# A change to a kernel

A Trainium2 kernel in raw Bass. Each change is traced through the code before it is run; then its result is given, and at the end why.

## The inputs

From the reference program:

~~~python
kernel_name = 'mk_adj_resnorm_d4_adj_r2_0bdf18'
~~~

The reference program's inputs, by name, type and shape:

~~~text
x: float32 [64, 128, 256]
adj: float32 [64, 128, 128]
nodemask: float32 [64, 128]
L0_gnn_W: float32 [256, 512]
L1_gnn_Wv: float32 [256, 256]
L1_gnn_bv: float32 [256]
L1_gnn_aw: float32 [512, 1]
L1_gnn_ab: float32 [1]
L1_gnn_Wk: float32 [3, 256, 256]
L1_gnn_bk: float32 [3, 256]
L2_gnn_Wqk: float32 [256, 512]
L2_gnn_Wv: float32 [256, 256]
L3_gnn_W_qk: float32 [128, 256]
L3_gnn_W_v: float32 [256, 256]
~~~

## The kernel

This version passes the check below. Parts that the changes do not touch are left out, as marked.

~~~python
from contextlib import ExitStack
import concourse.bass as bass
from concourse import mybir
F32 = mybir.dt.float32
F16 = mybir.dt.float16
ALU = mybir.AluOpType
ACT = mybir.ActivationFunctionType
AX_X = mybir.AxisListType.X
P = 128
G = 64
D = 256
C = D // P
ATT = 64
U = 8
QUAD = 4
SCALE = 64.0
PROD = SCALE * SCALE
DEG_EPS = 1e-6
ROW_EPS = 1e-12
LN_EPS = 1e-5
SLOPE = 0.2
N_LOADS = 12
BIAS_STEP = 7
PREP_ACT = 14
PREP_DVE = 27
QUEUE = 2
class Item:
    def __init__(self, index, pos):
        self.index, self.pos = index, pos
    def ring(self, depth):
        return self.pos % depth
    def count(self, back=0):
        return self.index + (1 - back)
class Step:
    def __init__(self, index, pos):
        self.index, self.pos = index, pos
    def item(self, offset):
        if isinstance(self.index, int) and not 0 <= self.index + offset < G:
            return None
        return Item(self.index + offset, (self.pos + offset) % U)
def run_steps(eng, lead, lag, body, first=1):
    first = max(first, -(-lag // U))
    last = (G - lead) // U
    for t in range(-lead, first * U):
        body(Step(t, t % U))
    with eng.Fori(first, last) as o:
        for v in range(U):
            body(Step(o * U + v, v))
    for t in range(last * U, G + lag):
        body(Step(t, t % U))
def wait(eng, sem, count):
    if isinstance(count, int) and count <= 0:
        return
    eng.wait_ge(sem, count)
def gnn_stack(nc, x_in, adj_in, mask_in, w0_in, wv1_in, bv1_in, aw1_in, ab1_in, wk1_in, bk1_in,
              wqk2_in, wv2_in, wqk3_in, wv3_in, out):
    with ExitStack() as ctx:
        def sb(name, shape, dt=F32):
            return ctx.enter_context(nc.sbuf_tensor(name, shape, dt))
        def sem(name):
            return ctx.enter_context(nc.semaphore(name))
# ... lines 62 to 76 left out
        score_c = sb("score_c", [P, 1])
        ident = sb("ident", [P, P])
        ident16 = sb("ident16", [P, P], F16)
# ... lines 80 to 82 left out
        def staged(words):
            a = used[0]
            used[0] += 2 * words
            assert used[0] <= G * 2 * P
            return stage[:, a:a + 2 * words].bitcast(F32)
# ... lines 88 to 98 left out
        def ring_of(layer, shape, dt=F32):
            size = 2 // (1 if dt == F32 else 2)
            for n in shape:
                size *= n
            at = taken[layer]
            taken[layer] += size
            flat = shared[:, at:at + size]
            flat = flat.bitcast(F32) if dt == F32 else flat
            names = "abc"[:len(shape)]
            sizes = dict(zip(names[1:], shape[1:]))
            return flat.rearrange(f"p ({' '.join(names)}) -> p {' '.join(names)}", **sizes)
# ... lines 110 to 128 left out
        lk = ring_of(1, [2, P])
# ... lines 130 to 132 left out
        rsum = sb("rsum", [P, 2, 1])
        rinv = sb("rinv", [P, 2, 1])
        tr = ring_of(1, [2, 2, P], F16)
        tr_t = ring_of(1, [2, 2, P], F16)
        yh = ring_of(1, [2, 2, D], F16)
        zh = ring_of(1, [2, 2, D], F16)
        hr = ring_of(1, [2, D])
# ... lines 140 to 145 left out
        pexp = ring_of(2, [2, P])[0:QUAD]
        psums = sb("psums", [QUAD, 2, 1])
        pinv = sb("pinv", [QUAD, 2, 1])
        prow = ring_of(2, [2, P])[0:QUAD]
# ... lines 150 to 152 left out
        bst = sb("bst", [P, 8, 6])
# ... lines 154 to 157 left out
        bank = [ctx.enter_context(nc.psum_tensor(f"bank{i}", [P, 512], F32)) for i in range(8)]
        bank16 = [b[:].bitcast(F16) for b in bank]
# ... lines 160 to 167 left out
        prep_dve = sem("prep_dve")
# ... lines 169 to 186 left out
        xwb_done = sem("xwb_done")
        xwa_done = sem("xwa_done")
        u_done = sem("u_done")
        lk_done = sem("lk_done")
# ... lines 191 to 193 left out
        rinv_done = sem("rinv_done")
        thi_done = sem("thi_done")
        tlo_done = sem("tlo_done")
        trt_done = sem("trt_done")
        tt_done = sem("tt_done")
        yhi_done = sem("yhi_done")
        ylo_done = sem("ylo_done")
        ty_done = sem("ty_done")
        zhi_done = sem("zhi_done")
        zlo_done = sem("zlo_done")
        tz_done = sem("tz_done")
        relu_done = sem("relu_done")
# ... lines 206 to 215 left out
        pexp_done = [None, None, sem("pexp_done2"), sem("pexp_done3")]
        pinv_done = [None, None, sem("pinv_done2"), sem("pinv_done3")]
        prow_done = [None, None, sem("prow_done2"), sem("prow_done3")]
# ... lines 219 to 221 left out
        res_done = [sem(f"res_done{n}") for n in range(4)]
        stats_done = [sem(f"stats_done{n}") for n in range(4)]
# ... lines 224 to 229 left out
        RES_LAG = [1, 1, 6, 6]
        NORM_LAG = [r + 6 for r in RES_LAG]
        block = ctx.enter_context(nc.Block())
        @block.sync
        def _(sp):
            def load(q, i):
                sp.dma_start(adj[:, bass.ds(q * QUAD, QUAD), :],
                             adj_in[bass.ds(q * QUAD, QUAD)].rearrange("g n m -> n g m"))\
                    .then_inc(a_loaded[i], 16)
                sp.dma_start(x[:, bass.ds(q * QUAD, QUAD), :],
                             x_in[bass.ds(q * QUAD, QUAD)].rearrange("g n d -> n g d"))\
                    .then_inc(x_loaded[i], 16)
            for i in range(QUEUE):
                load(i, i)
            with sp.Fori(1, G // QUAD // QUEUE) as r:
                for i in range(QUEUE):
                    sp.wait_ge(a_loaded[i], 16 * r)
                    sp.wait_ge(x_loaded[i], 16 * r)
                    load(r * QUEUE + i, i)
            with sp.Fori(0, G // 2) as h:
                sp.wait_ge(norm_done[3], 2 * h + 2)
                sp.dma_start(out[bass.ds(h * 2, 2)].rearrange("g n d -> n g d"),
                             x[:, bass.ds(h * 2, 2), :]).then_inc(stored, 16)
            sp.wait_ge(stored, 16 * (G // 2))
        @block.gpsimd
        def _(pool):
            nc.gpsimd.memset(ident[:], 0.0).then_inc(ident_ready, 1)
            nc.gpsimd.memset(ident16[:], 0.0).then_inc(ident_ready, 1)
            pool.wait_ge(ident_ready, 2)
            for m in (ident, ident16):
                nc.gpsimd.affine_select(out=m[:], in_=m[:], compare_op=ALU.not_equal, fill=1.0, base=0,
                                        pattern=[[-1, P]], channel_multiplier=1).then_inc(ident_ready, 1)
            nc.gpsimd.memset(minus_half[:], -0.5).then_inc(pool_ready, 1)
            pool.wait_ge(pool_ready, 1)
            nc.gpsimd.tensor_tensor(rstd[:, 0, :], minus_half[:], minus_half[:], ALU.mult).then_inc(pool_ready, 1)
            pool.wait_ge(pool_ready, 2)
            def inverse_root(n, g):
                if g is None or g.pos % QUAD != QUAD - 1:
                    return
                r = g.ring(8) // QUAD
                wait(pool, veps_done[n], g.count())
                if n and isinstance(g.index, int) and g.index < U:
                    pool.wait_ge(norm_done[n - 1], G)
                wait(pool, norm_done[n], g.count(8))
                nc.gpsimd.tensor_tensor(rstd[:, r, :], veps[:, r, :], minus_half[:], ALU.pow)\
                    .then_inc(rstd_done[n], QUAD)
            def step0(s):
                if g := s.item(3):
                    if g.pos % QUAD == 0:
                        pool.wait_ge(x_loaded[g.pos // QUAD], (g.index - g.pos) * 2 + 16)
                    wait(pool, tr0_done, g.count(2))
                    nc.gpsimd.tensor_copy(x_fixed[:, g.ring(2), :], x[:, g.index, :])\
                        .then_inc(x_fixed_done, 1)
                inverse_root(0, s.item(-RES_LAG[0] - 1))
            run_steps(pool, 3, RES_LAG[0] + 1, step0, first=2)
            for n in (1, 2, 3):
                def step(s, n=n):
                    if g := s.item(3):
                        wait(pool, hi_done[n], g.count())
                        wait(pool, (trx_done if n == 1 else ax_done if n == 2 else trx_done)[n], g.count(4))
                        nc.gpsimd.tensor_tensor(lo[:, g.ring(4), :], x[:, g.index, :], hi[:, g.ring(4), :],
                                                ALU.subtract).then_inc(lo_done[n], 1)
                    inverse_root(n, s.item(-RES_LAG[n] - 1))
                run_steps(pool, 3, RES_LAG[n] + 1, step, first=2)
        @block.scalar
        def _(act):
            act.dma_start(w0_nat, w0_in.rearrange("(c p) f -> p c f", p=P)).then_inc(w0_loaded, 16)
            act.dma_start(mask_nat[0:G, :], mask_in).then_inc(w0_loaded, 16)
            loads = [
                (rows[:, 0:2 * D], aw1_in.rearrange("(a n) -> a n", a=1)),
# ... lines 300 to 312 left out
            act.wait_ge(prep_pe, 1)
            nc.scalar.activation(w0[:, 0, :], bank[0][:], ACT.Copy).then_inc(prep_act, 1)
            nc.scalar.activation(w0[:, 1, :], bank[1][:], ACT.Copy).then_inc(prep_act, 1)
            nc.scalar.activation(mask_t[:], bank[7][:, 0:G], ACT.Copy).then_inc(prep_act, 1)
            act.wait_ge(prep_pe, 2)
            nc.scalar.activation(wqk2_t[:, 0:2, :].rearrange("p a d -> p (a d)"), bank[2][:], ACT.Copy)\
# ... lines 319 to 322 left out
            nc.scalar.activation(w3_f[:, :, 0:P], bank[5][:, 0:C * P].rearrange("p (c e) -> p c e", c=C),
                                 ACT.Copy).then_inc(prep_act, 1)
            nc.scalar.activation(w3_f[:, :, P:3 * P], bank[6][:].rearrange("p (c e) -> p c e", c=C),
                                 ACT.Copy).then_inc(prep_act, 1)
            act.wait_ge(prep_pe, 4)
            nc.scalar.activation(w2_f[:, :, 0:D], bank[4][:].rearrange("p (c e) -> p c e", c=C),
                                 ACT.Copy).then_inc(prep_act, 1)
            act.wait_ge(prep_pe, 5)
            nc.scalar.activation(bcast[:, 0:2 * D], bank[0][:], ACT.Copy).then_inc(prep_act, 1)
            nc.scalar.activation(bcast[:, 2 * D:4 * D], bank[1][:], ACT.Copy).then_inc(prep_act, 1)
            nc.scalar.activation(bsum[:, 3:4], bank[2][:, 0:1], ACT.Copy).then_inc(prep_act, 1)
            act.wait_ge(w_loaded, 16 * N_LOADS)
            nc.scalar.activation(w1[0][:, :, 0:3 * D], wk_f.rearrange("p c k f -> p c (k f)"), ACT.Copy,
                                 scale=SCALE).then_inc(prep_act, 1)
            act.wait_ge(prep_act, 8)
            nc.scalar.activation(w2[0][:], w2_f, ACT.Copy, scale=SCALE).then_inc(prep_act, 1)
            nc.scalar.activation(w3[0][:], w3_f, ACT.Copy, scale=SCALE).then_inc(prep_act, 1)
            act.wait_ge(prep_act, PREP_ACT)
            act.wait_ge(prep_dve, PREP_DVE)
            def step0(s):
                if g := s.item(2):
                    wait(act, tr0_done, g.count())
                    wait(act, ay_done, g.count(4))
                    nc.scalar.activation(xa[:, g.ring(4), :], bank[g.ring(2)][:, 0:D + P], ACT.Copy)\
                        .then_inc(xa_done, 1)
                    nc.scalar.activation(an_t[:, g.index, 0, :], bank[g.ring(2)][:, D:D + P], ACT.Copy)
                    nc.scalar.activation(am_t[:, g.index, 0, :], bank[g.ring(2)][:, D:D + P], ACT.Copy,
                                         scale=mask_t[:, bass.ds(g.index, 1)]).then_inc(ahi_done, 1)
                if g := s.item(0):
                    wait(act, xw0_done, g.count())
                    nc.scalar.activation(y0[:, g.ring(4), :], bank[2 + g.ring(4)][:, D:2 * D], ACT.Copy,
                                         scale=1.0 / SCALE).then_inc(y0_done, 1)
            run_steps(act, 2, 0, step0)
            def split_hi(n, g):
                wait(act, norm_done[n - 1], g.count())
                wait(act, (trx_done if n != 2 else ax_done)[n], g.count(4))
                if n > 1 and isinstance(g.index, int) and g.index < 4:
                    act.wait_ge((trx_done if n != 3 else ax_done)[n - 1], G)
                nc.scalar.activation(hi[:, g.ring(4), :], x[:, g.index, :], ACT.Copy).then_inc(hi_done[n], 1)
            def save_xt(n, g, last_reader, depth=8):
                wait(act, trx_done[n], g.count())
                wait(act, last_reader[n], g.count(depth))
                if n > 1 and isinstance(g.index, int) and g.index < depth:
                    act.wait_ge(last_reader[n - 1], G)
                nc.scalar.activation(xt[:, g.ring(8), :, :].rearrange("p c n -> p (c n)"),
                                     bank16[g.ring(2)][:, 0:4 * P], ACT.Copy).then_inc(xt_done[n], 1)
            def step1(s):
                if g := s.item(-1):
                    wait(act, tz_done, g.count())
                    wait(act, res_done[1], g.count(2))
                    nc.scalar.activation(hr[:, g.ring(2), :], bank[4 + g.ring(2)][:, 0:D], ACT.Relu,
                                         scale=1.0 / SCALE).then_inc(relu_done, 1)
                if g := s.item(3):
                    split_hi(1, g)
                if g := s.item(0):
                    wait(act, trt_done, g.count())
                    wait(act, tz_done, g.count(2))
                    nc.scalar.activation(tr_t[:, g.ring(2), :, :].rearrange("p h n -> p (h n)"),
                                         bank16[6 + g.ring(2)][:, 0:2 * P], ACT.Copy).then_inc(tt_done, 1)
                if g := s.item(2):
                    save_xt(1, g, xt_last)
                if g := s.item(0):
                    wait(act, ty_done, g.count())
                    nc.scalar.activation(zh[:, g.ring(2), 0, :], bank[4 + g.ring(2)][:, D:2 * D], ACT.Copy,
                                         scale=1.0 / SCALE).then_inc(zhi_done, 1)
                if g := s.item(1):
                    wait(act, lk_done, g.count())
                    wait(act, alpha_done, g.count(2))
                    nc.scalar.activation(ex[:, g.ring(2), :], lk[:, g.ring(2), :], ACT.Exp,
                                         scale=1.0 / PROD).then_inc(ex_done, 1)
                    wait(act, ty_done, g.count(2))
                    nc.scalar.activation(yh[:, g.ring(2), 0, :], bank[2 + g.ring(2)][:, 0:D], ACT.Copy,
                                         scale=1.0 / SCALE).then_inc(yhi_done, 1)
            run_steps(act, 3, 1, step1)
            def softmax_exp(n, g):
                r = g.ring(8) // QUAD
                wait(act, nmax_done[n], g.count())
                wait(act, pback[n], g.count(8))
                if n == 3 and isinstance(g.index, int) and g.index < U:
                    act.wait_ge(pback[2], G)
                nc.scalar.activation(pexp[:, r, :], bank[7][0:QUAD, 0:P], ACT.Exp, bias=nmax[:, r, :],
                                     accum_out=psums[:, r, :]).then_inc(pexp_done[n], QUAD)
            def step2(s):
                if g := s.item(3):
# ... lines 407 to 409 left out
                if g := s.item(1):
                    wait(act, qx_done[2], g.count())
                    wait(act, dot_done[2], g.count(2))
                    if isinstance(g.index, int) and g.index < 2:
                        act.wait_ge(res_done[1], G)
                    nc.scalar.activation(hr[:, g.ring(2), :], bank[2 + g.ring(2)][:, 0:D], ACT.Copy)\
                        .then_inc(q_saved[2], 1)
# ... lines 417 to 419 left out
            def step3(s):
# ... lines 421 to 424 left out
                if g := s.item(1):
# ... lines 426 to 429 left out
                    nc.scalar.activation(kh[:, g.ring(2), 0, :], bank[2 + g.ring(2)][:, ATT:2 * ATT], ACT.Copy,
                                         scale=1.0 / SCALE).then_inc(khi_done, 1)
                if (g := s.item(-1)) and g.pos % QUAD == QUAD - 1:
                    softmax_exp(3, g)
            run_steps(act, 3, 1, step3, first=2)
        @block.vector
        def _(dve):
            done = [0]
            def prep(ins):
                done[0] += 1
                ins.then_inc(prep_dve, 1)
                dve.wait_ge(prep_dve, done[0])
            v = nc.vector
            prep(v.memset(ones1[:], 1.0))
# ... lines 444 to 473 left out
            prep(v.scalar_tensor_tensor(out=w1[1][:, :, 0:3 * D], in0=wk_f.rearrange("p c k f -> p c (k f)"),
                                        scalar=SCALE, in1=w1[0][:, :, 0:3 * D], op0=ALU.mult, op1=ALU.subtract))
            prep(v.scalar_tensor_tensor(out=w2[1][:], in0=w2_f, scalar=SCALE, in1=w2[0][:],
                                        op0=ALU.mult, op1=ALU.subtract))
            prep(v.scalar_tensor_tensor(out=w3[1][:], in0=w3_f, scalar=SCALE, in1=w3[0][:],
                                        op0=ALU.mult, op1=ALU.subtract))
            assert done[0] == PREP_DVE, done
            def norm_tail(n, s):
                r_lag = RES_LAG[n]
                scale2 = 1.0 if n == 0 else PROD
                to = 1.0 / PROD if n < 3 else 1.0
                if g := s.item(-r_lag - 1):
                    dve.wait_ge(prep_dve, PREP_DVE)
                    wait(dve, stats_done[n], g.count())
                    v.bn_aggr(mv[:, g.ring(8) // QUAD, g.ring(QUAD), :], bst[:, g.ring(8), :])\
                        .then_inc(aggr_done[n], 1)
                    if g.pos % QUAD == QUAD - 1:
                        r = g.ring(8) // QUAD
                        wait(dve, aggr_done[n], g.count())
                        v.tensor_scalar(veps[:, r, :], mv[:, r, :, 1], scale2 * LN_EPS, to, ALU.add, ALU.mult)\
                            .then_inc(veps_done[n], QUAD)
                if g := s.item(-r_lag):
                    dve.wait_ge(prep_dve, PREP_DVE)
                    wait(dve, res_done[n], g.count())
                    v.bn_stats(bst[:, g.ring(8), :], x[:, g.index, :]).then_inc(stats_done[n], 1)
                if (g := s.item(-r_lag - 2)) and g.pos % QUAD == QUAD - 1:
                    r = g.ring(8) // QUAD
                    wait(dve, rstd_done[n], g.count())
                    v.scalar_tensor_tensor(out=nb[:, r, :], in0=mv[:, r, :, 0], scalar=-1.0,
                                           in1=rstd[:, r, :], op0=ALU.mult, op1=ALU.mult)\
                        .then_inc(nb_done[n], QUAD)
                if g := s.item(-NORM_LAG[n]):
                    r, k = g.ring(8) // QUAD, g.ring(QUAD)
                    wait(dve, nb_done[n], g.count(-(QUAD - 1 - k)))
                    v.tensor_scalar(x[:, g.index, :], x[:, g.index, :], rstd[:, r, k:k + 1],
                                    nb[:, r, k:k + 1], ALU.mult, ALU.add).then_inc(norm_done[n], 1)
            def step0(s):
                if g := s.item(-1):
                    wait(dve, ay_done, g.count())
                    v.scalar_tensor_tensor(out=x[:, g.index, :], in0=bank[2 + g.ring(4)][:, 0:D], scalar=0.0,
                                           in1=x[:, g.index, :], op0=ALU.max, op1=ALU.add)\
                        .then_inc(res_done[0], 1)
                norm_tail(0, s)
                if (g := s.item(4)) and g.pos % QUAD == 0:
                    r = g.pos // QUAD
                    cols = bass.ds(g.index, QUAD)
                    dve.wait_ge(a_loaded[r], (g.index - g.pos) * 2 + 16)
                    v.tensor_reduce(dg[:, r, :], adj[:, cols, :], AX_X, ALU.add).then_inc(deg_done, QUAD)
                    wait(dve, deg_done, g.count(1 - QUAD))
                    v.tensor_scalar(deg_m[:, cols], dg[:, r, :], DEG_EPS, None, ALU.max)\
                        .then_inc(degm_done, QUAD)
                    wait(dve, degm_done, g.count(1 - QUAD))
                    v.reciprocal(rdeg[:, r, :], deg_m[:, cols]).then_inc(rdeg_done, QUAD)
                if g := s.item(3):
                    r, k = g.pos // QUAD, g.pos % QUAD
                    wait(dve, rdeg_done, g.count(k + 1 - QUAD))
                    wait(dve, tr0_done, g.count(4))
                    v.tensor_scalar(an[:, g.ring(4), :], adj[:, g.index, :], rdeg[:, r, k:k + 1], SCALE,
                                    ALU.mult, ALU.mult).then_inc(an_done, 1)
                if g := s.item(2):
                    wait(dve, ahi_done, g.count())
                    a_t = bank[g.ring(2)][:, D:D + P]
                    v.tensor_tensor(an_t[:, g.index, 1, :], a_t, an_t[:, g.index, 0, :], ALU.subtract)
                    v.scalar_tensor_tensor(out=am_t[:, g.index, 1, :], in0=a_t,
                                           scalar=mask_t[:, bass.ds(g.index, 1)], in1=am_t[:, g.index, 0, :],
                                           op0=ALU.mult, op1=ALU.subtract).then_inc(alo_done, 1)
            run_steps(dve, 4, NORM_LAG[0], step0)
            def step1(s):
                if g := s.item(-1):
                    wait(dve, relu_done, g.count())
                    v.tensor_tensor(x[:, g.index, :], x[:, g.index, :], hr[:, g.ring(2), :], ALU.add)\
                        .then_inc(res_done[1], 1)
                norm_tail(1, s)
                if g := s.item(1):
                    xwb = bank[2 + g.ring(2)]
                    wait(dve, xwb_done, g.count())
                    v.tensor_scalar(u[:, g.ring(2), :], xwb[:, D + 2:D + 2 + P], xwb[:, D:D + 1],
                                    score_c[:, 0:1], ALU.add, ALU.add).then_inc(u_done, 1)
                    wait(dve, u_done, g.count())
                    v.scalar_tensor_tensor(out=lk[:, g.ring(2), :], in0=u[:, g.ring(2), :], scalar=SLOPE,
                                           in1=u[:, g.ring(2), :], op0=ALU.mult, op1=ALU.max)\
                        .then_inc(lk_done, 1)
                if g := s.item(0):
                    wait(dve, zhi_done, g.count())
                    v.scalar_tensor_tensor(out=zh[:, g.ring(2), 1, :], in0=bank[4 + g.ring(2)][:, D:2 * D],
                                           scalar=1.0 / SCALE, in1=zh[:, g.ring(2), 0, :],
                                           op0=ALU.mult, op1=ALU.subtract).then_inc(zlo_done, 1)
                if g := s.item(1):
                    r = g.ring(2)
                    wait(dve, ex_done, g.count())
                    v.scalar_tensor_tensor(out=alpha[:, r, :], in0=adj[:, g.index, :], scalar=1.0,
                                           in1=ex[:, r, :], op0=ALU.mult, op1=ALU.mult,
                                           accum_out=asum[:, r, :]).then_inc(alpha_done, 1)
                    wait(dve, yhi_done, g.count())
                    v.scalar_tensor_tensor(out=yh[:, r, 1, :], in0=bank[2 + r][:, 0:D], scalar=1.0 / SCALE,
                                           in1=yh[:, r, 0, :], op0=ALU.mult, op1=ALU.subtract)\
                        .then_inc(ylo_done, 1)
                    wait(dve, alpha_done, g.count())
                    v.tensor_scalar(rsum[:, r, :], asum[:, r, :], ROW_EPS, 1.0 / SCALE, ALU.add, ALU.mult)\
                        .then_inc(rsum_done, 1)
                    wait(dve, rsum_done, g.count())
                    v.reciprocal(rinv[:, r, :], rsum[:, r, :]).then_inc(rinv_done, 1)
                    wait(dve, rinv_done, g.count())
                    v.tensor_scalar(tr[:, r, 0, :], alpha[:, r, :], rinv[:, r, :], None, ALU.mult)\
                        .then_inc(thi_done, 1)
                    wait(dve, thi_done, g.count())
                    v.scalar_tensor_tensor(out=tr[:, r, 1, :], in0=alpha[:, r, :], scalar=rinv[:, r, :],
                                           in1=tr[:, r, 0, :], op0=ALU.mult, op1=ALU.subtract)\
                        .then_inc(tlo_done, 1)
            run_steps(dve, 1, NORM_LAG[1], step1)
            v.tensor_scalar(logit_d[:], deg_m[:], 1.0 / (8 * PROD * PROD), None, ALU.mult)\
                .then_inc(coef_done, 1)
            v.scalar_tensor_tensor(out=logit_c[:], in0=deg_m[:], scalar=1.0 / (16 * PROD * PROD),
                                   in1=mask_t[:], op0=ALU.mult, op1=ALU.mult).then_inc(coef_done, 1)
            dve.wait_ge(coef_done, 2)
            def gate_steps(n, width, s):
                if (g := s.item(-3)) and g.pos % QUAD == QUAD - 1:
                    r = g.ring(8) // QUAD
                    wait(dve, pback[n], g.count())
                    v.tensor_copy(pcol[:, r, :], bank[7][:, P:P + QUAD]).then_inc(pcol_done[n], QUAD)
                if g := s.item(-RES_LAG[n]):
                    r, k = g.ring(8) // QUAD, g.ring(QUAD)
                    wait(dve, v_done[n], g.count())
                    wait(dve, pcol_done[n], g.count(k + 1 - QUAD))
                    v.scalar_tensor_tensor(out=x[:, g.index, :], in0=bank[4 + g.ring(2)][:, 0:D],
                                           scalar=pcol[:, r, k:k + 1], in1=x[:, g.index, :],
                                           op0=ALU.mult, op1=ALU.add).then_inc(res_done[n], 1)
                norm_tail(n, s)
                if (g := s.item(-1)) and g.pos % QUAD == QUAD - 1:
                    r = g.ring(8) // QUAD
                    wait(dve, turned[n], g.count())
                    v.tensor_reduce(pmax[:, r, :], bank[7][0:QUAD, 0:P], AX_X, ALU.max)\
                        .then_inc(pmax_done[n], QUAD)
                    wait(dve, pmax_done[n], g.count())
                    v.tensor_scalar(nmax[:, r, :], pmax[:, r, :], -1.0, None, ALU.mult)\
                        .then_inc(nmax_done[n], QUAD)
                if n == 3 and (g := s.item(1)):
                    wait(dve, khi_done, g.count())
                    v.scalar_tensor_tensor(out=kh[:, g.ring(2), 1, :], in0=bank[2 + g.ring(2)][:, ATT:2 * ATT],
                                           scalar=1.0 / SCALE, in1=kh[:, g.ring(2), 0, :],
                                           op0=ALU.mult, op1=ALU.subtract).then_inc(klo_done, 1)
                if g := s.item(0):
                    r, k = g.ring(8) // QUAD, g.ring(QUAD)
                    wait(dve, ax_done[n], g.count())
                    wait(dve, q_saved[n], g.count())
                    v.scalar_tensor_tensor(out=junk[:, g.ring(2), 0:width],
                                           in0=bank[2 + g.ring(2)][:, D:D + width], scalar=1.0,
                                           in1=(hr if n == 2 else qs)[:, g.ring(2), :],
                                           op0=ALU.mult, op1=ALU.mult, accum_out=dots[:, r, k:k + 1])\
                        .then_inc(dot_done[n], 1)
                    if k == QUAD - 1:
                        wait(dve, dot_done[n], g.count())
                        v.tensor_tensor(logits[:, r, :], dots[:, r, :],
                                        (logit_c if n == 2 else logit_d)[:, bass.ds(g.index - k, QUAD)],
                                        ALU.mult).then_inc(logit_done[n], QUAD)
                if (g := s.item(-2)) and g.pos % QUAD == QUAD - 1:
                    r = g.ring(8) // QUAD
                    wait(dve, pexp_done[n], g.count())
                    v.reciprocal(pinv[:, r, :], psums[:, r, :]).then_inc(pinv_done[n], QUAD)
                    wait(dve, pinv_done[n], g.count())
                    v.tensor_scalar(prow[:, r, :], pexp[:, r, :], pinv[:, r, :], 1.0 / SCALE,
                                    ALU.mult, ALU.mult).then_inc(prow_done[n], QUAD)
            run_steps(dve, 0, NORM_LAG[2], lambda s: gate_steps(2, D, s))
            run_steps(dve, 1, NORM_LAG[3], lambda s: gate_steps(3, ATT, s))
        @block.tensor
        def _(pe):
            pe.wait_ge(ident_ready, 4)
            pe.wait_ge(w0_loaded, 32)
            for c in range(C):
                for half in range(2):
                    for o in range(2):
                        at = half * D + o * P
                        nc.tensor.transpose(bank[c][:, at:at + P],
                                            w0_nat[:, o, half * D + c * P:half * D + (c + 1) * P], ident[:])
            nc.tensor.transpose(bank[7][:, 0:G], mask_nat[0:G, :], ident[0:G, 0:G]).then_inc(prep_pe, 1)
            pe.wait_ge(w_loaded, 16 * N_LOADS)
            for a in range(4):
# ... lines 651 to 667 left out
            t.then_inc(prep_pe, 1)
            pe.wait_ge(prep_dve, BIAS_STEP)
            nc.tensor.matmul(bank[0][:], ones_row[:], rows[:, 0:2 * D], start=True, stop=True)
            nc.tensor.matmul(bank[1][:], ones_row[:], rows[:, 2 * D:4 * D], start=True, stop=True)
            nc.tensor.matmul(bank[2][:, 0:2], ones_row[:], rows[:, 4 * D:4 * D + 2], start=True, stop=True)\
                .then_inc(prep_pe, 1)
            pe.wait_ge(prep_act, 11)
            def split_product(dst, left, right, first, last=True):
                for n, (a, b) in enumerate(((0, 0), (0, 1), (1, 0))):
                    m = nc.tensor.matmul(dst, left(a), right(b), start=first and n == 0, stop=last and n == 2,
                                         skip_group_check=True)
                return m
            def step0(s):
                if g := s.item(2):
                    wait(pe, x_fixed_done, g.count())
                    wait(pe, an_done, g.count())
                    wait(pe, alo_done, g.count(2))
                    b = bank[g.ring(2)]
                    for c in range(C):
                        nc.tensor.transpose(b[:, c * P:(c + 1) * P], x_fixed[:, g.ring(2), c * P:(c + 1) * P],
                                            ident[:])
                    nc.tensor.transpose(b[:, D:D + P], an[:, g.ring(4), :], ident[:]).then_inc(tr0_done, 1)
                if g := s.item(1):
                    wait(pe, xa_done, g.count())
                    wait(pe, res_done[0], g.count(4))
                    for c in range(C):
                        m = nc.tensor.matmul(bank[2 + g.ring(4)][:], xa[:, g.ring(4), c * P:(c + 1) * P],
                                             w0[:, c, :], start=(c == 0), stop=False, skip_group_check=True)
                    m.then_inc(xw0_done, 1)
                if g := s.item(0):
                    wait(pe, y0_done, g.count())
                    nc.tensor.matmul(bank[2 + g.ring(4)][:, 0:D], xa[:, g.ring(4), D:D + P], y0[:, g.ring(4), :],
                                     start=False, stop=True, skip_group_check=True).then_inc(ay_done, 1)
            run_steps(pe, 2, 0, step0)
            def turn_x(n, g):
                wait(pe, lo_done[n], g.count())
                wait(pe, xt_done[n], g.count(2))
                for h, part in enumerate((hi, lo)):
                    for c in range(C):
                        at = (2 * h + c) * P
                        t = nc.tensor.transpose(bank16[g.ring(2)][:, at:at + P],
                                                part[:, g.ring(4), c * P:(c + 1) * P], ident16[:])
                t.then_inc(trx_done[n], 1)
            def times_x(dst, g, w, a, b, first):
                for c in range(C):
                    m = split_product(dst, lambda h: xt[:, g.ring(8), 2 * h + c, :],
                                      lambda h: w[h][:, c, a:b], first and c == 0, c == C - 1)
                return m
            def step1(s):
                if g := s.item(1):
                    b = bank[2 + g.ring(2)]
                    wait(pe, xt_done[1], g.count())
                    wait(pe, ylo_done, g.count(2))
                    times_x(b[:, 0:D + 2], g, w1, 2 * D, 3 * D + 2, True)
                    for c in range(C):
                        m = split_product(b[:, D + 2:D + 2 + P], lambda h: vj[h][:, c, :],
                                          lambda h: xt[:, g.ring(8), 2 * h + c, :], False, c == C - 1)
                    m.then_inc(xwb_done, 1)
                if g := s.item(0):
                    wait(pe, tlo_done, g.count())
                    wait(pe, tt_done, g.count(2))
                    for h in range(2):
                        t = nc.tensor.transpose(bank16[6 + g.ring(2)][:, h * P:(h + 1) * P],
                                                tr[:, g.ring(2), h, :], ident16[:])
                    t.then_inc(trt_done, 1)
                if g := s.item(2):
                    turn_x(1, g)
                if g := s.item(0):
                    wait(pe, tt_done, g.count())
                    wait(pe, ylo_done, g.count())
                    split_product(bank[4 + g.ring(2)][:, D:2 * D], lambda h: tr_t[:, g.ring(2), h, :],
                                  lambda h: yh[:, g.ring(2), h, :], False).then_inc(ty_done, 1)
                if g := s.item(1):
                    b = bank[4 + g.ring(2)]
                    wait(pe, relu_done, g.count(2))
                    times_x(b[:], g, w1, 0, 2 * D, True)
                    nc.tensor.matmul(b[:, 0:D], ones1[:], bias1[:], start=False, stop=False,
                                     skip_group_check=True).then_inc(xwa_done, 1)
                if g := s.item(0):
                    wait(pe, zlo_done, g.count())
                    split_product(bank[4 + g.ring(2)][:, 0:D], lambda h: tr_t[:, g.ring(2), h, :],
                                  lambda h: zh[:, g.ring(2), h, :], False).then_inc(tz_done, 1)
            pe.wait_ge(alo_done, G)
            pe.wait_ge(res_done[0], G)
            run_steps(pe, 2, 0, step1)
            def gate_steps(n, s):
                if g := s.item(0):
                    b = bank[2 + g.ring(2)]
                    wait(pe, q_saved[n], g.count())
                    if n == 2:
                        split_product(b[:, D:2 * D], lambda h: am_t[:, g.index, h, :],
                                      lambda h: (hi, lo)[h][:, g.ring(4), :], False).then_inc(ax_done[2], 1)
                    else:
                        wait(pe, klo_done, g.count())
                        split_product(b[:, D:D + ATT], lambda h: an_t[:, g.index, h, :],
                                      lambda h: kh[:, g.ring(2), h, :], False).then_inc(ax_done[3], 1)
                if g := s.item(2):
                    turn_x(n, g)
                if g := s.item(1):
                    wait(pe, xt_done[n], g.count())
                    wait(pe, dot_done[n], g.count(2))
                    width = D if n == 2 else 2 * ATT
                    times_x(bank[2 + g.ring(2)][:, 0:width], g, w2 if n == 2 else w3, 0, width, True)\
                        .then_inc(qx_done[n], 1)
                if (g := s.item(-1)) and g.pos % QUAD == QUAD - 1:
                    wait(pe, logit_done[n], g.count())
                    wait(pe, pcol_done[n], g.count(4))
                    nc.tensor.matmul(bank[7][0:QUAD, 0:P], logits[:, g.ring(8) // QUAD, :], ident[:],
                                     start=True, stop=True).then_inc(turned[n], QUAD)
                if (g := s.item(-2)) and g.pos % QUAD == QUAD - 1:
                    wait(pe, prow_done[n], g.count())
                    nc.tensor.matmul(bank[7][:, P:P + QUAD], prow[:, g.ring(8) // QUAD, :],
                                     ident[0:QUAD, 0:QUAD], start=True, stop=True).then_inc(pback[n], QUAD)
                if g := s.item(1 - RES_LAG[n]):
                    wait(pe, res_done[n], g.count(2))
                    a = D if n == 2 else P
                    times_x(bank[4 + g.ring(2)][:, 0:D], g, w2 if n == 2 else w3, a, a + D, True)\
                        .then_inc(v_done[n], 1)
            pe.wait_ge(xt_done[1], G)
            pe.wait_ge(ylo_done, G)
            pe.wait_ge(relu_done, G)
            pe.wait_ge(tt_done, G)
            run_steps(pe, 2, RES_LAG[2] - 1, lambda s: gate_steps(2, s))
            pe.wait_ge(xt_done[2], G)
            pe.wait_ge(dot_done[2], G)
            pe.wait_ge(res_done[2], G)
            pe.wait_ge(pcol_done[2], G)
            run_steps(pe, 2, RES_LAG[3] - 1, lambda s: gate_steps(3, s))
_INPUTS = ["x", "adj", "nodemask", "L0_gnn_W", "L1_gnn_Wv", "L1_gnn_bv", "L1_gnn_aw", "L1_gnn_ab",
           "L1_gnn_Wk", "L1_gnn_bk", "L2_gnn_Wqk", "L2_gnn_Wv", "L3_gnn_W_qk", "L3_gnn_W_v"]
def kernel(**inputs):
# ... lines 799 to 803 left out
    for name in _INPUTS:
# ... lines 805 to 808 left out
        args.append(nc.dram_tensor(f"in_{name}", a.shape, mybir.dt.from_np(a.dtype), kind="ExternalInput").ap())
    out = nc.dram_tensor("out_x", (G, P, D), F32, kind="ExternalOutput").ap()
# ... lines 811 to 814 left out
~~~

## The check

Each version is built for the chip and then run in the instruction-level simulator with its race detector on. The run must end, and the outputs must be finite and agree with the reference within bounds. A version can fail by a data race, a semaphore race, a deadlock, NaN or inf, wrong values, a read of memory that it has not written, or a refusal by the build. The simulator fills memory that was never written with NaN and refuses most reads of bytes that still belong to an earlier tile.

## Change 1, to the kernel above

~~~diff
--- before.py
+++ after.py
@@ -283,14 +283,15 @@
                 inverse_root(0, s.item(-RES_LAG[0] - 1))
             run_steps(pool, 3, RES_LAG[0] + 1, step0, first=2)
             for n in (1, 2, 3):
-                def step(s, n=n):
-                    if g := s.item(3):
+                lead = 4 if n == 1 else 3
+                def step(s, n=n, lead=lead):
+                    if g := s.item(lead):
                         wait(pool, hi_done[n], g.count())
                         wait(pool, (trx_done if n == 1 else ax_done if n == 2 else trx_done)[n], g.count(4))
                         nc.gpsimd.tensor_tensor(lo[:, g.ring(4), :], x[:, g.index, :], hi[:, g.ring(4), :],
                                                 ALU.subtract).then_inc(lo_done[n], 1)
                     inverse_root(n, s.item(-RES_LAG[n] - 1))
-                run_steps(pool, 3, RES_LAG[n] + 1, step, first=2)
+                run_steps(pool, lead, RES_LAG[n] + 1, step, first=2)
         @block.scalar
         def _(act):
             act.dma_start(w0_nat, w0_in.rearrange("(c p) f -> p c f", p=P)).then_inc(w0_loaded, 16)
@@ -372,28 +373,29 @@
                     wait(act, res_done[1], g.count(2))
                     nc.scalar.activation(hr[:, g.ring(2), :], bank[4 + g.ring(2)][:, 0:D], ACT.Relu,
                                          scale=1.0 / SCALE).then_inc(relu_done, 1)
-                if g := s.item(3):
-                    split_hi(1, g)
                 if g := s.item(0):
                     wait(act, trt_done, g.count())
                     wait(act, tz_done, g.count(2))
                     nc.scalar.activation(tr_t[:, g.ring(2), :, :].rearrange("p h n -> p (h n)"),
                                          bank16[6 + g.ring(2)][:, 0:2 * P], ACT.Copy).then_inc(tt_done, 1)
-                if g := s.item(2):
+                if g := s.item(3):
                     save_xt(1, g, xt_last)
+                if g := s.item(4):
+                    split_hi(1, g)
                 if g := s.item(0):
                     wait(act, ty_done, g.count())
                     nc.scalar.activation(zh[:, g.ring(2), 0, :], bank[4 + g.ring(2)][:, D:2 * D], ACT.Copy,
                                          scale=1.0 / SCALE).then_inc(zhi_done, 1)
-                if g := s.item(1):
+                if g := s.item(2):
+                    wait(act, xwb_done, g.count())
+                    wait(act, ty_done, g.count(2))
+                    nc.scalar.activation(yh[:, g.ring(2), 0, :], bank[2 + g.ring(2)][:, 0:D], ACT.Copy,
+                                         scale=1.0 / SCALE).then_inc(yhi_done, 1)
                     wait(act, lk_done, g.count())
                     wait(act, alpha_done, g.count(2))
                     nc.scalar.activation(ex[:, g.ring(2), :], lk[:, g.ring(2), :], ACT.Exp,
                                          scale=1.0 / PROD).then_inc(ex_done, 1)
-                    wait(act, ty_done, g.count(2))
-                    nc.scalar.activation(yh[:, g.ring(2), 0, :], bank[2 + g.ring(2)][:, 0:D], ACT.Copy,
-                                         scale=1.0 / SCALE).then_inc(yhi_done, 1)
-            run_steps(act, 3, 1, step1)
+            run_steps(act, 4, 1, step1)
             def softmax_exp(n, g):
                 r = g.ring(8) // QUAD
                 wait(act, nmax_done[n], g.count())
@@ -478,11 +480,15 @@
             prep(v.scalar_tensor_tensor(out=w3[1][:], in0=w3_f, scalar=SCALE, in1=w3[0][:],
                                         op0=ALU.mult, op1=ALU.subtract))
             assert done[0] == PREP_DVE, done
-            def norm_tail(n, s):
-                r_lag = RES_LAG[n]
+            def norm_stats(n, s):
+                if g := s.item(-RES_LAG[n]):
+                    dve.wait_ge(prep_dve, PREP_DVE)
+                    wait(dve, res_done[n], g.count())
+                    v.bn_stats(bst[:, g.ring(8), :], x[:, g.index, :]).then_inc(stats_done[n], 1)
+            def norm_aggr(n, s):
                 scale2 = 1.0 if n == 0 else PROD
                 to = 1.0 / PROD if n < 3 else 1.0
-                if g := s.item(-r_lag - 1):
+                if g := s.item(-RES_LAG[n] - 1):
                     dve.wait_ge(prep_dve, PREP_DVE)
                     wait(dve, stats_done[n], g.count())
                     v.bn_aggr(mv[:, g.ring(8) // QUAD, g.ring(QUAD), :], bst[:, g.ring(8), :])\
@@ -492,11 +498,8 @@
                         wait(dve, aggr_done[n], g.count())
                         v.tensor_scalar(veps[:, r, :], mv[:, r, :, 1], scale2 * LN_EPS, to, ALU.add, ALU.mult)\
                             .then_inc(veps_done[n], QUAD)
-                if g := s.item(-r_lag):
-                    dve.wait_ge(prep_dve, PREP_DVE)
-                    wait(dve, res_done[n], g.count())
-                    v.bn_stats(bst[:, g.ring(8), :], x[:, g.index, :]).then_inc(stats_done[n], 1)
-                if (g := s.item(-r_lag - 2)) and g.pos % QUAD == QUAD - 1:
+            def norm_apply(n, s):
+                if (g := s.item(-RES_LAG[n] - 2)) and g.pos % QUAD == QUAD - 1:
                     r = g.ring(8) // QUAD
                     wait(dve, rstd_done[n], g.count())
                     v.scalar_tensor_tensor(out=nb[:, r, :], in0=mv[:, r, :, 0], scalar=-1.0,
@@ -507,6 +510,10 @@
                     wait(dve, nb_done[n], g.count(-(QUAD - 1 - k)))
                     v.tensor_scalar(x[:, g.index, :], x[:, g.index, :], rstd[:, r, k:k + 1],
                                     nb[:, r, k:k + 1], ALU.mult, ALU.add).then_inc(norm_done[n], 1)
+            def norm_tail(n, s):
+                norm_aggr(n, s)
+                norm_stats(n, s)
+                norm_apply(n, s)
             def step0(s):
                 if g := s.item(-1):
                     wait(dve, ay_done, g.count())
@@ -539,25 +546,6 @@
                                            op0=ALU.mult, op1=ALU.subtract).then_inc(alo_done, 1)
             run_steps(dve, 4, NORM_LAG[0], step0)
             def step1(s):
-                if g := s.item(-1):
-                    wait(dve, relu_done, g.count())
-                    v.tensor_tensor(x[:, g.index, :], x[:, g.index, :], hr[:, g.ring(2), :], ALU.add)\
-                        .then_inc(res_done[1], 1)
-                norm_tail(1, s)
-                if g := s.item(1):
-                    xwb = bank[2 + g.ring(2)]
-                    wait(dve, xwb_done, g.count())
-                    v.tensor_scalar(u[:, g.ring(2), :], xwb[:, D + 2:D + 2 + P], xwb[:, D:D + 1],
-                                    score_c[:, 0:1], ALU.add, ALU.add).then_inc(u_done, 1)
-                    wait(dve, u_done, g.count())
-                    v.scalar_tensor_tensor(out=lk[:, g.ring(2), :], in0=u[:, g.ring(2), :], scalar=SLOPE,
-                                           in1=u[:, g.ring(2), :], op0=ALU.mult, op1=ALU.max)\
-                        .then_inc(lk_done, 1)
-                if g := s.item(0):
-                    wait(dve, zhi_done, g.count())
-                    v.scalar_tensor_tensor(out=zh[:, g.ring(2), 1, :], in0=bank[4 + g.ring(2)][:, D:2 * D],
-                                           scalar=1.0 / SCALE, in1=zh[:, g.ring(2), 0, :],
-                                           op0=ALU.mult, op1=ALU.subtract).then_inc(zlo_done, 1)
                 if g := s.item(1):
                     r = g.ring(2)
                     wait(dve, ex_done, g.count())
@@ -568,19 +556,48 @@
                     v.scalar_tensor_tensor(out=yh[:, r, 1, :], in0=bank[2 + r][:, 0:D], scalar=1.0 / SCALE,
                                            in1=yh[:, r, 0, :], op0=ALU.mult, op1=ALU.subtract)\
                         .then_inc(ylo_done, 1)
+                    if s.pos == 0 and (before := s.item(-2)):
+                        wait(dve, res_done[1], before.count())
                     wait(dve, alpha_done, g.count())
                     v.tensor_scalar(rsum[:, r, :], asum[:, r, :], ROW_EPS, 1.0 / SCALE, ALU.add, ALU.mult)\
                         .then_inc(rsum_done, 1)
+                norm_aggr(1, s)
+                if g := s.item(1):
                     wait(dve, rsum_done, g.count())
-                    v.reciprocal(rinv[:, r, :], rsum[:, r, :]).then_inc(rinv_done, 1)
+                    v.reciprocal(rinv[:, g.ring(2), :], rsum[:, g.ring(2), :]).then_inc(rinv_done, 1)
+                norm_apply(1, s)
+                if g := s.item(1):
+                    r = g.ring(2)
                     wait(dve, rinv_done, g.count())
                     v.tensor_scalar(tr[:, r, 0, :], alpha[:, r, :], rinv[:, r, :], None, ALU.mult)\
                         .then_inc(thi_done, 1)
+                if g := s.item(-1):
+                    wait(dve, relu_done, g.count())
+                    v.tensor_tensor(x[:, g.index, :], x[:, g.index, :], hr[:, g.ring(2), :], ALU.add)\
+                        .then_inc(res_done[1], 1)
+                if g := s.item(1):
+                    r = g.ring(2)
                     wait(dve, thi_done, g.count())
                     v.scalar_tensor_tensor(out=tr[:, r, 1, :], in0=alpha[:, r, :], scalar=rinv[:, r, :],
                                            in1=tr[:, r, 0, :], op0=ALU.mult, op1=ALU.subtract)\
                         .then_inc(tlo_done, 1)
-            run_steps(dve, 1, NORM_LAG[1], step1)
+                if g := s.item(0):
+                    wait(dve, zhi_done, g.count())
+                    v.scalar_tensor_tensor(out=zh[:, g.ring(2), 1, :], in0=bank[4 + g.ring(2)][:, D:2 * D],
+                                           scalar=1.0 / SCALE, in1=zh[:, g.ring(2), 0, :],
+                                           op0=ALU.mult, op1=ALU.subtract).then_inc(zlo_done, 1)
+                if g := s.item(2):
+                    xwb = bank[2 + g.ring(2)]
+                    wait(dve, xwb_done, g.count())
+                    v.tensor_scalar(u[:, g.ring(2), :], xwb[:, D + 2:D + 2 + P], xwb[:, D:D + 1],
+                                    score_c[:, 0:1], ALU.add, ALU.add).then_inc(u_done, 1)
+                norm_stats(1, s)
+                if g := s.item(2):
+                    wait(dve, u_done, g.count())
+                    v.scalar_tensor_tensor(out=lk[:, g.ring(2), :], in0=u[:, g.ring(2), :], scalar=SLOPE,
+                                           in1=u[:, g.ring(2), :], op0=ALU.mult, op1=ALU.max)\
+                        .then_inc(lk_done, 1)
+            run_steps(dve, 2, NORM_LAG[1], step1)
             v.tensor_scalar(logit_d[:], deg_m[:], 1.0 / (8 * PROD * PROD), None, ALU.mult)\
                 .then_inc(coef_done, 1)
             v.scalar_tensor_tensor(out=logit_c[:], in0=deg_m[:], scalar=1.0 / (16 * PROD * PROD),
@@ -591,6 +608,13 @@
                     r = g.ring(8) // QUAD
                     wait(dve, pback[n], g.count())
                     v.tensor_copy(pcol[:, r, :], bank[7][:, P:P + QUAD]).then_inc(pcol_done[n], QUAD)
+                if (g := s.item(-2)) and g.pos % QUAD == QUAD - 1:
+                    r = g.ring(8) // QUAD
+                    wait(dve, pexp_done[n], g.count())
+                    v.reciprocal(pinv[:, r, :], psums[:, r, :]).then_inc(pinv_done[n], QUAD)
+                    wait(dve, pinv_done[n], g.count())
+                    v.tensor_scalar(prow[:, r, :], pexp[:, r, :], pinv[:, r, :], 1.0 / SCALE,
+                                    ALU.mult, ALU.mult).then_inc(prow_done[n], QUAD)
                 if g := s.item(-RES_LAG[n]):
                     r, k = g.ring(8) // QUAD, g.ring(QUAD)
                     wait(dve, v_done[n], g.count())
@@ -626,13 +650,6 @@
                         v.tensor_tensor(logits[:, r, :], dots[:, r, :],
                                         (logit_c if n == 2 else logit_d)[:, bass.ds(g.index - k, QUAD)],
                                         ALU.mult).then_inc(logit_done[n], QUAD)
-                if (g := s.item(-2)) and g.pos % QUAD == QUAD - 1:
-                    r = g.ring(8) // QUAD
-                    wait(dve, pexp_done[n], g.count())
-                    v.reciprocal(pinv[:, r, :], psums[:, r, :]).then_inc(pinv_done[n], QUAD)
-                    wait(dve, pinv_done[n], g.count())
-                    v.tensor_scalar(prow[:, r, :], pexp[:, r, :], pinv[:, r, :], 1.0 / SCALE,
-                                    ALU.mult, ALU.mult).then_inc(prow_done[n], QUAD)
             run_steps(dve, 0, NORM_LAG[2], lambda s: gate_steps(2, D, s))
             run_steps(dve, 1, NORM_LAG[3], lambda s: gate_steps(3, ATT, s))
         @block.tensor
@@ -714,7 +731,16 @@
                                       lambda h: w[h][:, c, a:b], first and c == 0, c == C - 1)
                 return m
             def step1(s):
-                if g := s.item(1):
+                if g := s.item(0):
+                    wait(pe, tlo_done, g.count())
+                    wait(pe, tt_done, g.count(2))
+                    for h in range(2):
+                        t = nc.tensor.transpose(bank16[6 + g.ring(2)][:, h * P:(h + 1) * P],
+                                                tr[:, g.ring(2), h, :], ident16[:])
+                    t.then_inc(trt_done, 1)
+                if g := s.item(3):
+                    turn_x(1, g)
+                if g := s.item(2):
                     b = bank[2 + g.ring(2)]
                     wait(pe, xt_done[1], g.count())
                     wait(pe, ylo_done, g.count(2))
@@ -723,15 +749,6 @@
                         m = split_product(b[:, D + 2:D + 2 + P], lambda h: vj[h][:, c, :],
                                           lambda h: xt[:, g.ring(8), 2 * h + c, :], False, c == C - 1)
                     m.then_inc(xwb_done, 1)
-                if g := s.item(0):
-                    wait(pe, tlo_done, g.count())
-                    wait(pe, tt_done, g.count(2))
-                    for h in range(2):
-                        t = nc.tensor.transpose(bank16[6 + g.ring(2)][:, h * P:(h + 1) * P],
-                                                tr[:, g.ring(2), h, :], ident16[:])
-                    t.then_inc(trt_done, 1)
-                if g := s.item(2):
-                    turn_x(1, g)
                 if g := s.item(0):
                     wait(pe, tt_done, g.count())
                     wait(pe, ylo_done, g.count())
@@ -749,7 +766,7 @@
                                   lambda h: zh[:, g.ring(2), h, :], False).then_inc(tz_done, 1)
             pe.wait_ge(alo_done, G)
             pe.wait_ge(res_done[0], G)
-            run_steps(pe, 2, 0, step1)
+            run_steps(pe, 3, 0, step1)
             def gate_steps(n, s):
                 if g := s.item(0):
                     b = bank[2 + g.ring(2)]
~~~

### Trace

1. Hunks in order.
   - Pool: layer-1 `lo` moves from item(3) to item(4), with `lead=4`.
   - ACT `step1`: `save_xt` 2→3, `split_hi` 3→4. `yh` hi and `ex` move 1→2. `yh` now precedes `ex` and has a new wait on `xwb_done`.
   - DVE: `norm_tail` is split into `norm_stats`, `norm_aggr` and `norm_apply`.
   - DVE `step1`: reordered, `u`/`lk` at item(2), a `res_done[1]` wait at pos 0, lead 2.
   - DVE `gate_steps`: the `pinv`/`prow` block moves up.
   - PE `step1`: transposes of `tr` come first, `turn_x` at 3, `xwb` at 2, lead 3.

2. Loop bounds. ACT and Pool with lead 4: `last` = 60//8 = 7. The largest looped index is 48+7+4 = 59, and the tail starts at 56. DVE: lead 2, lag 7, `first` = 1, `last` = 62//8 = 7; item(-7) starts at 1. PE: lead 3, `last` = 7. No index leaves 0..63, and prologue items below 0 return None.

3. Can the new leads deadlock? A middle step s=10:
   - PE: trt(10) needs tlo(10), DVE step 9. trx(13) needs lo(13), Pool step 9, and xt(11), ACT step 8. xwb(12) needs xt(12), ACT step 9, and ylo(10), DVE step 9. ty(10) needs tt(10), and tz(10) needs zlo(10).
   - ACT: relu(9) needs tz(9). tt(10) needs trt(10). save_xt(13) needs trx(13). hi(14) needs trx(10). zh(10) needs ty(10). yh(12) needs xwb(12) and ty(10). ex(12) needs lk(12).
   - DVE: alpha(11) needs ex(11), ACT step 9. res(9) needs relu(9). zlo(10) needs zhi(10), and u(12) needs xwb(12).
   Every edge points to an earlier step or an earlier point of this one.

4. First and last trips. At PE step -3 trx(0) waits for lo(0), made at Pool step -4 from hi(0) at ACT step -4, which needs only `norm_done[0]` ≥ 1. PE step -2 makes xwb(0); ACT step -2 writes yh(0); DVE step -2 makes u(0) and lk(0). At s=63 item(1) is None and zlo(63) still runs; s=64 runs relu(63) and res(63). The pos-0 wait at s=8 asks `res_done[1]` ≥ 7, and DVE has incremented it for item 6 at step 7. It cannot block for ever.

5. Normalisation. At step s aggr(s-2) waits for stats(s-2), issued at step s-1. nb(s-3) waits on `rstd_done`, made at Pool step s-1, whose lo(s+3) needs hi(s+3) and trx(s-1), both reachable. `bst` slot of s-1 was last aggregated at step s-7. stats(s-1) still waits for `res_done` of s-1. This closes for dependency and reuse.

6. Does writing `tr` before the relu wait lose the guard on PE's read? tr(s+1) overwrites tr(s-1), read by trt(s-1). DVE step s-1 waited on `zhi_done` for s-1, which follows ty(s-1), issued on PE after trt(s-1); the Trainium skill's TensorE page says matmuls complete in program order. The same edge covers `yh` lo(s+1) over s-1.

7. Other rings.
   - yh hi(s+2) over s waits on ty(s).
   - ex(s+2) over s waits on `alpha_done` for s.
   - lk(s+2) over s follows `ex_done` for s+1.
   - zh lo(s) over s-2 follows relu(s-1), hence tz(s-2).
   - hi(s+4) and lo(s+4) over s wait on trx(s).
   - xt(s+3) over s-5: the definition of `xt_last` is not printed, but ACT has waited tz(s-1), behind xwa(s) on PE.
   - hr(s-1) waits on res(s-3).

8. PE writes to banks. trx(s+3) into bank (s+3)%2 waits for xt(s+1). xwb(s+2) into bank 2+s%2 waits ylo(s), which follows yhi(s) and, in DVE order, u(s). xwa(s+1) waits relu(s-1). trt(s) into bank 6+s%2 waits tt(s-2). No PE write meets a read of its bank.

9. Do two engines now read one bank together? Take item 12, in bank[2]. DVE does `wait(dve, xwb_done, g.count())`, then `v.tensor_scalar(u..., xwb[:, D + 2:D + 2 + P], xwb[:, D:D + 1]`. ACT does `wait(act, xwb_done, g.count())` and `wait(act, ty_done, g.count(2))`, then `nc.scalar.activation(yh..., bank[2 + g.ring(2)][:, 0:D]`. The old order was u(12) → lk(12) → `lk_done` → ex(12) → yh(12), so DVE's read had finished. The moved block waits for `lk_done` only after yh has been issued.

10. Does another edge order them? Before u(12), DVE step 10 waits for other engines on ex(11), yhi(11), rstd(7), relu(9), zhi(10) and xwb(12); none contains yhi(12). Before yh(12), ACT waits on tz(9), res(7), trt(10), tz(8), trx(13), `xt_last[1]` for item 5, `norm_done[0]` for item 14, trx(10), ty(10) and xwb(12). trx(13) needs lo(13) only, and ty(10) needs ylo(10); none needs u(12). After zhi(10) and xwb(12) DVE runs zlo(10) then u(12), while ACT runs yh(12). Both reads cover 128 partitions of the same 2 KiB bank, columns 0..255 against 256 and 258..385.

11. Is a read against a read harmless? The columns are disjoint and neither writes. The Trainium skill's PSUM page says the rule is per bank and quadrant: a ScalarE read with a VectorE read on one bank and quadrant raised the collision on every measured execute, disjoint columns included, and mostly returned wrong data. So the pair is a bank conflict. Whether the simulator reports a pair of reads is not shown. The pair recurs for all 64 items.

12. Gate layers. prow(g) at step g+2 waits on pexp(g), made at ACT step g+1 in the printed layer-3 line; the layer-2 counterpart is left out. pexp(g) needs nmax(g), DVE step g+1. The slot of g-8 was released by the `pback` wait at DVE step g-5. Bank 7 stays chained: pmax → pexp → prow → pback → pcol. Its move closes.

13. Weighing. Bounds, rings, PE writes and progress all hold. The one opened place is u(g) against yh(g) in bank[2 + g%2], whose only ordering went with the `lk_done` wait. It should be met in the first layer-1 steps, if the detector counts two readers of one bank. If it counts only pairs with a write, the version would pass. The forecast is a bank conflict, with real doubt on that point.

Verdict before the run: it fails with a data race (chance of passing: 42 in 100).

### Result

The version failed with a data race.

~~~text
PsumBankConflict: PSUM bank conflict (core 0): Activation READ(bank2) and the earlier DVE READ(bank2) both use PSUM bank 2, partitions 0-31, and nothing orders them: the earlier instruction is DVE instruction #556 and engine Activation is only synchronized with DVE instructions through #548.
Prior Instruction I-3495 : DVE TensorScalarPtr wait:S[xwb_done]>=1 out=[dt.float32@shared_set:[[3072, 128], [1, 128]]] in=[dt.float32@bank2_set+258:[[512, 128], [1, 128]], dt.float32@bank2_set+256:[[512, 128], [1, 1]], dt.float32@score_c_set:[[1, 128], [1, 1]]] op0=AluOpType.add reverse0=False op1=AluOpType.add reverse1=False apply_transpose=False is_tensor_scalar_addr=False is_scalar_tensor_tensor=False is_tensor_tensor_scan=False negate_second_output=False  update:S[u_done]++1
Current Instruction I-1284 : ACT Activation wait:S[xwb_done]>=1 out=[dt.float16@shared_set+3072:[[6144, 128], [1, 256]]] in=[dt.float32@bank2_set:[[512, 128], [1, 256]], 0, 0.015625, 0] func=ActivationFunctionType.Copy  update:S[yhi_done]++1
~~~

## Trying a fix

Step 9 found it: DVE #556, reading `bank2_set+258` and `+256`, is `u`; I-1284, incrementing `yhi_done`, is `yh`. Both wait for `xwb_done` ≥ 1, so item 0. ACT, synchronized only through #548, needs `u_done` before `yh`; nothing else need move.

~~~diff
--- before.py
+++ after.py
@@ -389,4 +389,5 @@
                 if g := s.item(2):
                     wait(act, xwb_done, g.count())
+                    wait(act, u_done, g.count())
                     wait(act, ty_done, g.count(2))
                     nc.scalar.activation(yh[:, g.ring(2), 0, :], bank[2 + g.ring(2)][:, 0:D], ACT.Copy,
~~~

Each `yh` read now follows the `u` read of its item, and `ylo` already waits for `yhi_done`. The added wait cannot close a cycle: ACT waits for the later `lk_done` in the same block, and DVE needs only the previous item's `yhi_done` before `u`. DVE alone increments `u_done`, in order, so the count is safe. What remains is a second conflict hidden behind item 0, or a dependence in left-out ring layouts; the printed rings show none. Chance of passing: 88 in 100.

The patched version passed the check.

The pass confirms that ordering `u` before `yh` removes the conflict and that nothing hidden behind item 0 fails the check; the patched version was not run on a chip. The patch cures the fault and keeps every move of the change, giving up only the overlap of the two reads. "DVE needs only the previous item's `yhi_done` before `u`" is too narrow: `ex_done`, `relu_done` and `zhi_done` are waited for too. Moving the `lk_done` wait ahead of `yh` would also serve.

## Why change 1 failed

PSUM accesses by two engines are ordered by bank and quadrant, reads against reads included, as the Trainium skill's PSUM page has it. Before the change the `lk_done` wait stood ahead of both `ex` and `yh` on ACT's in-order queue, and so protected the pair. A chip would be harmed when the reads overlap, which the shared release invites; this kernel was not run there.

The trace in hindsight. The forecast was right, and by the real cause. Steps 9 and 10 decided it: the lost `lk_done` wait, then the list of remaining waits, none of which contains `u`. Step 10's "trx(13) needs lo(13) only" is false: `turn_x` also waits for xt(11), as step 3 lists. That wait does not contain u(12) either, so the conclusion stands. The bounds in step 2 recount correctly: `last` = 7 on all four engines, with 59 the largest looped index. Step 13's open doubt, "if it counts only pairs with a write, the version would pass", is settled: the checker reports two reads. Its expectation of the first layer-1 steps is also borne out, at item 0. Step 7 on `xt_last` and step 12 on the layer-2 counterpart touched left-out lines and said so; the patched version leaves both as the change had them, and it passed.

To carry over. When an access to PSUM moves ahead of a wait, check whether that wait was also what ordered it against another engine's access to the same bank and quadrant; disjoint columns and the absence of a write do not excuse the pair.
